# A change to a kernel

A Trainium2 kernel in Tile for eight cores. Each change is traced through the code before it is run; then its result is given, and at the end why.

## The inputs

From the reference program:

~~~python
kernel_name = 'mk_seq_postln_d1_jaxref_r4_756a73'
~~~

The reference program's inputs, by name, type and shape, before any split over the cores:

~~~text
L0_attn_batch: bfloat16 [16, 1024, 256]
L0_attn_W_qkv: bfloat16 [256, 768]
L0_attn_u_qkv: bfloat16 [768]
L0_attn_sigma_qkv: bfloat16 [1]
L0_attn_W_proj: bfloat16 [256, 256]
L0_attn_u_proj: bfloat16 [256]
L0_attn_sigma_proj: bfloat16 [1]
L0_ffn_weight_fp8: bfloat16 [256, 256]
L0_ffn_bias: bfloat16 [256]
L0_ffn_input_scale: bfloat16 [1]
L0_ffn_weight_scale: bfloat16 [1]
~~~

## The kernel

This version passes the check below. Parts that the changes do not touch are left out, as marked.

~~~python
import itertools
import numpy as np
import concourse.bass as bass
from concourse.kernels.custom_comms.mesh import tile_mesh_allgather_device
from concourse import mybir
from concourse.libnrt import PhysicalAddress, get_dma_mask_from_physical, logical_to_physical_core_id
F32 = mybir.dt.float32
BF16 = mybir.dt.bfloat16
I32 = mybir.dt.int32
ALU = mybir.AluOpType
ACTF = mybir.ActivationFunctionType
P = 128
D = 256
HEADS = 16
SEQ = 1024
NB = 2
NT = SEQ // P
EPS = 1e-5
CHUNKS = [(0, 0, 4), (1, 0, 4), (0, 4, 4), (1, 4, 2), (1, 6, 1), (1, 7, 1)]
CAPS = (1, 2, 2)
BANK = 512
def input_shard_spec():
    return {"L0_attn_batch": (("core_a", "core_b", "hbm"), None, None)}
def super_units(heads, qt0, nqt):
    units = []
    m = 2 if nqt == 4 else 4
    for i in range(0, len(heads), m):
        some = heads[i:i + m]
        full = [(h, kt, qt0 + j) for h in some for kt in range(qt0) for j in range(nqt)]
        rows = [[(h, qt0 + j, qt0 + q) for q in range(j, nqt)] for j in range(nqt) for h in some]
        if nqt == 4:
            rows = rows[0:2] + [rows[2] + rows[6], rows[3] + rows[7], rows[4] + rows[5]]
        stream = [blk for row in rows for blk in row] + full
        assert len(stream) % 4 == 0
        for c in range(0, len(stream), 4):
            segs = []
            for h, kt, qt in stream[c:c + 4]:
                if segs and segs[-1][0] == h and segs[-1][1] == kt and segs[-1][2] + segs[-1][3] == qt:
                    segs[-1][3] += 1
                else:
                    segs.append([h, kt, qt, 1])
            units.append(segs)
    return units
def kernel(tc, ins, outs):
# ... lines 45 to 52 left out
    with contextlib.ExitStack() as st:
        cpool = st.enter_context(tc.tile_pool(name="const", bufs=1))
        work = st.enter_context(tc.tile_pool(name="work", bufs=2))
        ppool = st.enter_context(tc.tile_pool(name="pp", bufs=9))
        spsum = st.enter_context(tc.tile_pool(name="spsum", bufs=1, space=bass.MemoryType.PSUM))
        mpsum = st.enter_context(tc.tile_pool(name="mpsum", bufs=3, space=bass.MemoryType.PSUM))
        xs = cpool.tile([P, NB * NT, D], BF16, name="xs")
        ident = cpool.tile([P, P], BF16, name="ident")
        par = cpool.tile([P, 8], F32, name="par")
        wqkv = cpool.tile([P, 2, 3 * D], BF16, name="wqkv")
        uq = cpool.tile([1, 3 * D], BF16, name="uq")
        wp = cpool.tile([P, 2, D], BF16, name="wp")
        up = cpool.tile([P, D], BF16, name="up")
        wf = cpool.tile([P, 2, D], BF16, name="wf")
        bias = cpool.tile([P, D], BF16, name="bias")
        scal = cpool.tile([P, 4], BF16, name="scal")
# ... lines 69 to 79 left out
        warm = cpool.tile([P, 1], F32, name="warm")
        nc.vector.memset(warm[:], 0.0)
        nc.scalar.activation(warm[:], warm[:], ACTF.Exp)
        ones = cpool.tile([P, P], F32, name="ones")
# ... lines 84 to 94 left out
        kT = cpool.tile([P, 8, 2, NB * SEQ], BF16, name="kT")
        flags = cpool.tile([P, 8, 1], F32, name="flags")
        recs = cpool.tile([P, NB * NT * HEADS], F32, name="recs")
        rec_pos = [0]
        zero = cpool.tile([P, 512], BF16, name="zero")
        nc.gpsimd.memset(zero[:], 0.0)
        kTz = kT[:].rearrange("p a g t -> p (a g) t")
        def clear_k(blk):
            kz = kT[:, :, 1, 0:512] if blk == 0 else kTz[:, :, blk * 512:(blk + 1) * 512]
            nc.sync.dma_start(out=kz, in_=zero[:].unsqueeze(1).to_broadcast([P, 8 if blk == 0 else 16, 512]))
        ones_b = cpool.tile([1, P], BF16, name="ones_b")
        nc.vector.memset(ones_b[:], 1.0)
        half = cpool.tile([P, 4], F32, name="half")
        nc.gpsimd.memset(half[:], 0.5)
        mhalf = cpool.tile([P, 4], F32, name="mhalf")
        nc.gpsimd.memset(mhalf[:], -0.5)
        xT = cpool.tile([P, 2, NB * SEQ], BF16, name="xT")
        qT = cpool.tile([P, 2, NB * SEQ], BF16, name="qT")
        v17 = cpool.tile([P, NB * NT, HEADS, 17], BF16, name="v17")
        nc.gpsimd.memset(v17[:, :, :, 16:17], 1.0)
        osb = cpool.tile([P, NB * NT, D], BF16, name="osb")
        every = [nc.dram_tensor(f"every{ci}", [P, 7, c[2], D], BF16) for ci, c in enumerate(CHUNKS)]
        def sigma(w, u, ncols, nm, pool, tag, act):
            wu = cpool.tile([P, 2], F32, name=f"wu_{nm}")
            for c in range(2):
                junk = work.tile([P, 3 * D], BF16, tag="junk", name="junk")
                nc.vector.scalar_tensor_tensor(
                    out=junk[:, :ncols], in0=w[:, c, :], scalar=1.0, in1=u,
                    op0=ALU.mult, op1=ALU.mult, accum_out=wu[:, c:c + 1])
            wub = cpool.tile([P, 2], BF16, name=f"wub_{nm}")
            nc.vector.tensor_copy(wub[:], wu[:])
            yield 2, 1.0, True
            nch = ncols // P
            ps = pool.tile([P, 512], F32, tag=tag, name="sig_ps")
            for j in range(nch):
                for c in range(2):
                    nc.tensor.matmul(ps[:, j:j + 1], lhsT=w[:, c, j * P:(j + 1) * P], rhs=wub[:, c:c + 1],
                                     start=(c == 0), stop=(c == 1))
            sq = cpool.tile([P, 2], F32, name=f"sq_{nm}")
            rsb = cpool.tile([P, 8], F32, name=f"rsb_{nm}")
            nc.vector.scalar_tensor_tensor(
                out=rsb[:, 6:8], in0=wub[:], scalar=1.0, in1=wub[:],
                op0=ALU.mult, op1=ALU.mult, accum_out=sq[:, 1:2])
            if act:
                nc.scalar.activation(rsb[:, :nch], ps[:, :nch], ACTF.Square, accum_out=sq[:, 0:1])
            else:
                nc.vector.tensor_copy(rsb[:, :nch], ps[:, :nch])
                nc.vector.scalar_tensor_tensor(
                    out=rsb[:, :nch], in0=rsb[:, :nch], scalar=1.0, in1=rsb[:, :nch],
                    op0=ALU.mult, op1=ALU.mult, accum_out=sq[:, 0:1])
            yield 1, 0.3, True
            tot = pool.tile([P, 512], F32, tag=tag, name="sig_tot")
            nc.tensor.matmul(tot[:, 0:2], lhsT=ones[:], rhs=sq[:], start=True, stop=True)
            r = cpool.tile([P, 1], F32, name=f"r_{nm}")
            nc.vector.reciprocal(r[:], tot[:, 0:1])
            if act:
                nc.vector.scalar_tensor_tensor(out=qsc[:], in0=tot[:, 1:2], scalar=sig2[:], in1=r[:], op0=ALU.mult, op1=ALU.mult)
            ratio = cpool.tile([P, 1], F32, name=f"ratio_{nm}")
            nc.vector.tensor_tensor(ratio[:], tot[:, 1:2], r[:], op=ALU.mult)
            rat[nm] = ratio
            yield 1, 0.3
        rat = {}
        def k_mm(blk, g, pool, tag):
            tok = slice(blk * 512, (blk + 1) * 512)
            kp = pool.tile([P, 512], F32, tag=tag, name="k_ps")
            for h in range(2):
                nc.tensor.matmul(kp[:], lhsT=wqkv[:, h, D + g * P:D + (g + 1) * P], rhs=xT[:, h, tok],
                                 start=(h == 0), stop=(h == 1))
            kf = work.tile([P, 512], BF16, tag="kf", name="kf", bufs=3)
            return kp, kf
        def k_mask(blk, g, kf, which):
            tok = slice(blk * 512, (blk + 1) * 512)
            for a in which:
                nc.vector.tensor_scalar(kT[:, a, g, tok], kf[:], par[:, a:a + 1], None, op0=ALU.mult)
        def q_mm(blk, g, pool, tag):
            tok = slice(blk * 512, (blk + 1) * 512)
            qp = pool.tile([P, 512], F32, tag=tag, name="q_ps")
            for h in range(2):
                nc.tensor.matmul(qp[:], lhsT=wqkv[:, h, g * P:(g + 1) * P], rhs=xT[:, h, tok],
                                 start=(h == 0), stop=(h == 1))
            return qp
        def q_ev(blk, g, qp):
            tok = slice(blk * 512, (blk + 1) * 512)
            nc.vector.tensor_scalar(qT[:, g, tok], qp[:], qsc[:], None, op0=ALU.mult)
        def v_part(blk, tt, pool, tag, act):
            t0 = blk * 4
            vp = pool.tile([P, 2, D], F32, tag=tag, name="v_ps")
            for t in range(2):
                a = (t0 + tt * 2 + t) * P
                for h in range(2):
                    nc.tensor.matmul(vp[:, t, :], lhsT=xT[:, h, a:a + P], rhs=wqkv[:, h, 2 * D:3 * D],
                                     start=(h == 0), stop=(h == 1))
            o, i = (v17[:, t0 + tt * 2:t0 + tt * 2 + 2, :, 0:16], vp[:].rearrange("p t (h e) -> p t h e", h=HEADS))
            if act:
                nc.scalar.activation(o, i, ACTF.Copy)
            else:
                nc.vector.tensor_copy(o, i)
        def kq_gen(blk, g):
            kp, kf = k_mm(blk, g, mpsum, "m")
            nc.vector.tensor_copy(kf[:], kp[:])
            yield 1, 0.65, True
            tok = slice(blk * 512, (blk + 1) * 512)
            for a in range(8):
                nc.sync.dma_start(out=kT[16 * a:16 * a + 16, a, g, tok], in_=kf[16 * a:16 * a + 16, :])
            q_ev(blk, g, q_mm(blk, g, mpsum, "m"))
            yield 1, 0.65, True
        def qkv_gen(blk):
            t0 = blk * 4
            tok = slice(blk * 512, (blk + 1) * 512)
            tp = mpsum.tile([P, 2, 512], BF16, tag="m", name="xt_ps")
            for h in range(2):
                for t in range(4):
                    nc.tensor.transpose(tp[:, h, t * P:(t + 1) * P], xs[:, t0 + t, h * P:(h + 1) * P], ident[:])
            for h in range(2):
                nc.vector.tensor_copy(xT[:, h, tok], tp[:, h, :])
            yield 2, 1.2, True
            for g in range(2):
                yield from kq_gen(blk, g)
            if blk == 2:
                clear_k(1)
                clear_k(3)
            for tt in range(2):
                v_part(blk, tt, mpsum, "m", False)
                yield 1, 0.6, True
        M_ALL = {mybir.EngineType.PE, mybir.EngineType.Activation, mybir.EngineType.DVE, mybir.EngineType.SP}
        order = st.enter_context(tc.manual_schedule(engines=M_ALL))
        clear_k(0)
        clear_k(2)
        ub = spsum.tile([P, 2, 512], F32, tag="s2", name="ub")
# ... lines 224 to 227 left out
        xt_a = spsum.tile([P, 2, 512], F32, tag="s1", name="xt_a")
        xt_b = spsum.tile([P, 1, 512], F32, tag="s0", name="xt_b")
        sg = sigma(wqkv, ub, 3 * D, "qkv", mpsum, "m", True)
        next(sg)
        for h, tpp in enumerate((xt_a, xt_b)):
# ... lines 233 to 235 left out
            if h == 0:
                nc.vector.tensor_copy(xT[:, h, 0:512], tv[:, 0:512])
            else:
                nc.scalar.activation(xT[:, h, 0:512], tv[:, 0:512], ACTF.Copy)
        kp0, kf0 = k_mm(0, 0, mpsum, "m")
        nc.scalar.activation(kf0[:], kp0[:], ACTF.Copy)
        next(sg)
        qp0 = xt_a[:, 1, :]
        for h in range(2):
            nc.tensor.matmul(qp0, lhsT=wqkv[:, h, 0:P], rhs=xT[:, h, 0:512], start=(h == 0), stop=(h == 1))
        k_mask(0, 0, kf0, (0, 1))
        sig2 = cpool.tile([P, 1], F32, name="sig2")
        qsc = cpool.tile([P, 1], F32, name="qsc")
        nc.gpsimd.tensor_tensor(sig2[:], scal[:, 0:1], scal[:, 0:1], op=ALU.mult)
        nc.gpsimd.tensor_scalar(sig2[:], sig2[:], 0.25, None, op0=ALU.mult)
        next(sg)
        nc.vector.tensor_scalar(qT[:, 0, 0:512], qp0, qsc[:], None, op0=ALU.mult)
        k_mask(0, 0, kf0, (2, 3, 4, 5, 6, 7))
        v_part(0, 0, mpsum, "m", False)
        def rest0():
            yield from kq_gen(0, 1)
        s12 = cpool.tile([P, 1], F32, name="s12")
        sc_f = cpool.tile([P, 4], F32, name="sc_f")
        inv_is = cpool.tile([P, 1], F32, name="inv_is")
        eps2 = cpool.tile([P, 1], F32, name="eps2")
        is2 = cpool.tile([P, 1], F32, name="is2")
        eis2 = cpool.tile([P, 1], F32, name="eis2")
        tail = [False]
        bias_z = cpool.tile([P, D], F32, name="bias_z")
        wfT = cpool.tile([P, 2, D], BF16, name="wfT")
        fsc = sc_f[:, 3:4]
        def prep():
            yield from sigma(wp, up[:], D, "proj", mpsum, "m", False)
            nc.vector.tensor_copy(sc_f[:], scal[:])
            r12 = cpool.tile([P, 1], F32, name="r12")
            root = cpool.tile([P, 1], F32, name="root12")
            nc.vector.tensor_tensor(r12[:], rat["qkv"][:], rat["proj"][:], op=ALU.mult)
            nc.gpsimd.tensor_tensor(root[:], r12[:], half[:, 0:1], op=ALU.pow)
            yield 1, 0.2
            nc.vector.scalar_tensor_tensor(out=s12[:], in0=root[:], scalar=sc_f[:, 0:1], in1=sc_f[:, 1:2], op0=ALU.mult, op1=ALU.mult)
            ais = cpool.tile([P, 1], F32, name="ais")
            nc.vector.scalar_tensor_tensor(out=ais[:], in0=sc_f[:, 2:3], scalar=-1.0, in1=sc_f[:, 2:3], op0=ALU.mult, op1=ALU.max)
            nc.vector.reciprocal(inv_is[:], ais[:])
            nc.vector.tensor_tensor(is2[:], ais[:], ais[:], op=ALU.mult)
            nc.vector.tensor_scalar(eis2[:], is2[:], EPS, None, op0=ALU.mult)
            nc.vector.scalar_tensor_tensor(out=eps2[:], in0=inv_is[:], scalar=EPS, in1=inv_is[:], op0=ALU.mult, op1=ALU.mult)
            nc.vector.tensor_scalar(bias_z[:], bias[:], inv_is[:], None, op0=ALU.mult)
            yield 0, 0.6, True
            wft_ps = mpsum.tile([P, 2, D], BF16, tag="m", name="wft_ps")
            for i in range(2):
                for o in range(2):
                    nc.tensor.transpose(wft_ps[:, i, o * P:(o + 1) * P], wf[:, o, i * P:(i + 1) * P], ident[:])
            nc.vector.tensor_copy(wfT[:], wft_ps[:])
            yield 1, 0.4
        class Chunk:
            pass
        def make_chunk(ci, b, qt0, nqt):
            ch = Chunk()
            ch.ci, ch.b, ch.qt0, ch.nqt = ci, b, qt0, nqt
            ch.attn = work.tile([P, 4, D], BF16, tag="attn", name="attn")
            hgs = [(0, 0), (0, 1), (1, 0), (1, 1)]
            per = {1: 4, 2: 2, 3: 2, 4: 1}[nqt]
            ch.supers = [hgs[i:i + per] for i in range(0, 4, per)]
            ch.units = []
            ch.avt = {}
            ch.left = {}
            for si, sup in enumerate(ch.supers):
                heads = [(g, a) for (g, sh) in sup for a in range(4 * sh, 4 * sh + 4)]
                us = super_units(heads, qt0, nqt)
                ch.units += [(si, u) for u in us]
                ch.left[si] = len(us)
            return ch
        class Grp:
            pass
        def emit_qk(G):
            ch = G.ch
            G.s_ps = spsum.tile([P, G.cap, 512], F32, tag="s%d" % G.slot, name="s_ps")
            for i, (si, segs) in enumerate(G.us):
                c0 = 0
                for ((g, a), kt, qlo, nq) in segs:
                    ktok = ch.b * SEQ + kt * P
                    qtok = ch.b * SEQ + qlo * P
                    nc.tensor.matmul(G.s_ps[:, i, c0:c0 + nq * P], lhsT=kT[:, a, g, ktok:ktok + P],
                                     rhs=qT[:, g, qtok:qtok + nq * P], start=True, stop=True)
                    c0 += nq * P
        def emit_exp(G):
            n = len(G.us)
            p_sb = ppool.tile([P, 2, 512], BF16, tag="p", name="p_sb")
            G.p_sb = p_sb
            nc.scalar.activation(p_sb[:, 0:n, :], G.s_ps[:, 0:n, :], ACTF.Exp)
            pos = []
            for i, (si, segs) in enumerate(G.us):
                c0 = 4 * i
                for (h, kt, qlo, nq) in segs:
                    if kt == qlo:
                        pos.append(c0)
                    c0 += nq
            pv = p_sb[:].rearrange("p c (j w) -> p (c j) w", w=P)
            while pos:
                n = 1
                if len(pos) > 1:
                    d = pos[1] - pos[0]
                    while n < len(pos) and pos[n] - pos[n - 1] == d:
                        n += 1
                v = pv[:, pos[0]:pos[n - 1] + 1:d, :] if n > 1 else pv[:, pos[0]:pos[0] + 1, :]
                nc.gpsimd.affine_select(out=v, in_=v, pattern=[[0, n], [1, P]],
                                        compare_op=ALU.is_ge, fill=0.0, base=0, channel_multiplier=-1)
                pos = pos[n:]
        def emit_av(G):
            ch = G.ch
            nqt, qt0, b = ch.nqt, ch.qt0, ch.b
            attn_v = ch.attn[:].rearrange("p t (g s x e) -> p t g s x e", g=2, s=2, x=4)
            done = 0.0
            for i, (si, segs) in enumerate(G.us):
                first = si not in ch.avt
                if first:
                    ch.avt[si] = mpsum.tile([P, nqt, len(ch.supers[si]), 4, 17], F32, tag="m", name="av_ps")
                av = ch.avt[si]
                ch.left[si] -= 1
                c0 = 0
                for bi, ((g, a), kt, qlo, nq) in enumerate(segs):
                    gi = ch.supers[si].index((g, a // 4))
                    for j in range(nq):
                        last = ch.left[si] == 0 and bi == len(segs) - 1 and j == nq - 1
                        nc.tensor.matmul(
                            av[:, qlo + j - qt0, gi, a % 4, :], lhsT=G.p_sb[:, i, c0:c0 + P],
                            rhs=v17[:, b * NT + kt, 8 * g + a, :],
                            start=first, stop=last, skip_group_check=True)
                        first = False
                        c0 += P
                if ch.left[si] == 0:
                    ng = len(ch.supers[si])
                    n0 = rec_pos[0]
                    rec_pos[0] += nqt * ng * 4
                    rec = recs[:, n0:n0 + nqt * ng * 4]
                    rv = rec.rearrange("p (t g r) -> p t g r", t=nqt, g=ng)
                    if ng == 4:
                        nc.vector.reciprocal(rv[:, 0], av[:, 0, :, :, 16])
                        nc.vector.tensor_tensor(
                            ch.attn[:, 0, :].rearrange("p (x e) -> p x e", e=16),
                            av[:, 0, :, :, 0:16].rearrange("p g x e -> p (g x) e"),
                            rec.unsqueeze(2).to_broadcast([P, 16, 16]), op=ALU.mult)
                        return 0.6
                    for gj, (gg, ss) in enumerate(ch.supers[si]):
                        nc.vector.reciprocal(rv[:, :, gj, :], av[:, :, gj, :, 16])
                        nc.vector.tensor_tensor(
                            attn_v[:, 0:nqt, gg, ss, :, :], av[:, :, gj, :, 0:16],
                            rv[:, :, gj, :].unsqueeze(3).to_broadcast([P, nqt, 4, 16]), op=ALU.mult)
                        done += 0.2 + 0.09 * nqt
            return done
        def post(ci, b, qt0, nqt, attn, exch=True):
            t0 = b * NT + qt0
            aT_ps = mpsum.tile([P, 2, 512], BF16, tag="m", name="aT_ps")
            for h in range(2):
                for t in range(nqt):
                    nc.tensor.transpose(aT_ps[:, h, t * P:(t + 1) * P], attn[:, t, h * P:(h + 1) * P], ident[:])
            aT = work.tile([P, 2, 256], BF16, tag="aT", name="aT", bufs=4)
            nc.vector.tensor_copy(aT[:, :, :nqt * P], aT_ps[:, :, :nqt * P])
            yield 2, 0.28 * nqt, True
            y = work.tile([P, 2, D], F32, tag="y", name="y", bufs=4)
            mv = work.tile([P, 4, 2], F32, tag="mv", name="mv", bufs=4)
            rstd = work.tile([P, 4], F32, tag="rstd", name="rstd", bufs=4)
            x1 = work.tile([P, 2, D], F32, tag="x1", name="x1", bufs=4)
            x1b = work.tile([P, 2, D], F32, tag="x1b", name="x1b", bufs=4)
            def norm_stats(src, extra):
                bss = []
                for t in range(nqt):
                    bs = work.tile([P, 6], F32, tag="bs", name="bs", bufs=8)
                    nc.vector.bn_stats(out=bs[:], in_=src[:, t, :])
                    bss.append(bs)
                    if t < nqt - 1:
                        yield 0, 0.4
                for t in range(nqt):
                    nc.vector.bn_aggr(out=mv[:, t, :], in_=bss[t][:])
                if tail[0]:
                    if extra:
                        nc.scalar.activation(rstd[:, :nqt], mv[:, :nqt, 1], ACTF.Sqrt, bias=eis2[:], scale=is2[:])
                    else:
                        nc.scalar.activation(rstd[:, :nqt], mv[:, :nqt, 1], ACTF.Sqrt, bias=eps2[:])
                    yield 2, 0.6
                    nc.vector.reciprocal(rstd[:, :nqt], rstd[:, :nqt])
                    return
                if extra:
                    nc.vector.tensor_scalar(rstd[:, :nqt], mv[:, :nqt, 1], EPS, is2[:], op0=ALU.add, op1=ALU.mult)
                else:
                    nc.vector.tensor_scalar(rstd[:, :nqt], mv[:, :nqt, 1], eps2[:], None, op0=ALU.add)
                nc.gpsimd.tensor_tensor(rstd[:, :nqt], rstd[:, :nqt], mhalf[:, :nqt], op=ALU.pow)
                yield 2, 0.6
            for tt in range(0, nqt, 2):
                n = min(2, nqt - tt)
                pj = mpsum.tile([P, 2, D], F32, tag="m", name="pj")
                for t in range(n):
                    for h in range(2):
                        nc.tensor.matmul(pj[:, t, :], lhsT=aT[:, h, (tt + t) * P:(tt + t + 1) * P], rhs=wp[:, h, :],
                                         start=(h == 0), stop=(h == 1))
                nc.vector.scalar_tensor_tensor(
                    out=y[:, tt:tt + n, :], in0=pj[:, :n, :], scalar=s12[:], in1=xs[:, t0 + tt:t0 + tt + n, :],
                    op0=ALU.mult, op1=ALU.add)
                yield 1, 0.33 * n, tt + 2 < nqt
            yield from norm_stats(y, True)
            xq = work.tile([P, 2, D], BF16, tag="xq", name="xq", bufs=4)
            pairs = [slice(t, min(t + 2, nqt)) for t in range(0, nqt, 2)]
            mags = [work.tile([P, 2, D], F32, tag="mag", name="mag", bufs=3) for _ in pairs]
            rqs = [work.tile([P, 2, D], F32, tag="rq", name="rq", bufs=3) for _ in pairs]
            for t in range(nqt):
                nc.vector.tensor_scalar(x1[:, t, :], y[:, t, :], mv[:, t, 0:1], rstd[:, t:t + 1],
                                        op0=ALU.subtract, op1=ALU.mult)
                if t % 2 == 1:
                    yield 0, 0.5
            for ts, mag in zip(pairs, mags):
                nn = ts.stop - ts.start
                nc.vector.tensor_scalar(mag[:, :nn, :].bitcast(I32), x1[:, ts, :].bitcast(I32), 0x7F800000, 0x00400000,
                                        op0=ALU.bitwise_and, op1=ALU.bitwise_or)
            yield 0, 0.7
            for ts, mag in zip(pairs, mags):
                nn = ts.stop - ts.start
                nc.vector.tensor_scalar(mag[:, :nn, :], mag[:, :nn, :], float(2 ** 20), 1.5 * 2 ** 14,
                                        op0=ALU.mult, op1=ALU.max)
            yield 0, 0.7
            for ts, mag, rq in zip(pairs, mags, rqs):
                nn = ts.stop - ts.start
                nc.vector.tensor_tensor(rq[:, :nn, :], x1[:, ts, :], mag[:, :nn, :], op=ALU.add)
                yield 0, 0.33 * nn
            for i, (ts, mag, rq) in enumerate(zip(pairs, mags, rqs)):
                nn = ts.stop - ts.start
                nc.vector.tensor_tensor(xq[:, ts, :], rq[:, :nn, :], mag[:, :nn, :], op=ALU.subtract)
                yield 0, 0.33 * nn
            for t in range(nqt):
                nc.vector.tensor_tensor(x1b[:, t, :], x1[:, t, :], bias_z[:], op=ALU.add)
                yield (1 if t == nqt - 1 else 0), 0.33, t == nqt - 1
            qT_ps = mpsum.tile([P, 2, 512], BF16, tag="m", name="qT_ps")
            for h in range(2):
                for t in range(nqt):
                    nc.tensor.transpose(qT_ps[:, h, t * P:(t + 1) * P], xq[:, t, h * P:(h + 1) * P], ident[:])
            xqT = work.tile([P, 2, 256], BF16, tag="xqT", name="xqT", bufs=4)
            nc.vector.tensor_scalar(xqT[:, :, :nqt * P], qT_ps[:, :, :nqt * P], 448.0, -448.0, op0=ALU.min, op1=ALU.max)
            yield 2, 0.28 * nqt, True
            for tt in range(0, nqt, 2):
                n = min(2, nqt - tt)
                fp = mpsum.tile([P, 2, D], F32, tag="m", name="fp")
                for t in range(n):
                    for h in range(2):
                        nc.tensor.matmul(fp[:, t, :], lhsT=xqT[:, h, (tt + t) * P:(tt + t + 1) * P], rhs=wfT[:, h, :],
                                         start=(h == 0), stop=(h == 1))
                nc.vector.scalar_tensor_tensor(
                    out=y[:, tt:tt + n, :], in0=fp[:, :n, :], scalar=fsc, in1=x1b[:, tt:tt + n, :],
                    op0=ALU.mult, op1=ALU.add)
                yield 1, 0.33 * n, tt + 2 < nqt
            yield from norm_stats(y, False)
            for t in range(nqt):
                nc.vector.tensor_scalar(osb[:, t0 + t, :], y[:, t, :], mv[:, t, 0:1], rstd[:, t:t + 1],
# ... lines 487 to 490 left out
        with tc.collective(replica_groups=[list(range(8))], shared_outs=[e[:] for e in every] + [flags[:]], sems=len(CHUNKS) + 1) as cc:
            def exchange(ci, b, qt0, nqt):
                t0 = b * NT + qt0
                sl = slice(t0, t0 + nqt)
                for arm in tc.SwitchCoreId([mybir.EngineType.Pool, mybir.EngineType.SP], n=128):
# ... lines 496 to 501 left out
                    else:
                        cc.wait_entry_barrier(synchronizes=[every[ci][:]])
                        total = sum(bin(get_dma_mask_from_physical(
                            logical_to_physical_core_id(base + r, arm.node_id_4), root.phys)).count("1") for r in range(1, 8))
                        cc.wait_inc(cc.sems[ci], total, acquire=[every[ci][:]])
                        nc.sync.dma_start(out=outv[0, b, :, qt0:qt0 + nqt, :], in_=osb[:, sl, :])
                        for t in range(nqt):
                            nc.sync.dma_start(out=outv[1:8, b, :, qt0 + t, :],
                                              in_=every[ci][:, :, t, :].rearrange("p r d -> r p d"))
            chunks = {}
            fill = []
            names = {}
            now = [0]
            def add(name, gen, pe=True):
                ent = [gen, now[0], name, pe]
                fill.append(ent)
                names[name] = ent
            budget = [0.0]
            pes = [0]
            def step(ent):
                try:
                    y_ = next(ent[0])
                    ent[1] = now[0] + 2 * y_[0]
                    ent[3] = len(y_) > 2 and y_[2]
                    budget[0] -= y_[1]
                    return True
                except StopIteration:
                    fill.remove(ent)
                    names.pop(ent[2], None)
                    return False
            def run_fill(width):
                budget[0] = min(budget[0] + width * 0.00075, 1.0)
                pes[0] = min(pes[0] + width / 1280, 1)
                while budget[0] > 0:
                    for ent in list(fill):
                        if ent[1] <= now[0] and (pes[0] >= 1 or not ent[3]):
                            pes[0] -= 1 if ent[3] else 0
                            step(ent)
                            break
                    else:
                        return
            def drain(name):
                while name in names:
                    step(names[name])
            seq = []
            for ci, (b, qt0, nqt) in enumerate(CHUNKS):
                chunks[ci] = ch = make_chunk(ci, b, qt0, nqt)
                for u in ch.units:
                    if seq and seq[-1].ch is ch and len(seq[-1].us) < seq[-1].cap:
                        seq[-1].us.append(u)
                    else:
                        G = Grp()
# ... lines 554 to 557 left out
            def qk(i):
                if i >= len(seq):
                    return
                G = seq[i]
                if G is not seq[0] and G.ch is not seq[i - 1].ch and G.ch.ci in need:
                    drain(need[G.ch.ci])
                if G.ch.ci == 0 and any(u[0] > 1 for u in G.us):
                    drain("rest0")
                emit_qk(G)
            add("rest0", rest0())
            add("qkv2", qkv_gen(2))
            add("qkv1", qkv_gen(1))
            add("qkv3", qkv_gen(3))
            AHEAD, LAG = 3, 3
            nbad = cpool.tile([P, 2], F32, name="nbad")
            mine = cpool.tile([P, 1], F32, name="mine")
            nrec = NB * NT * HEADS
            nlast = CHUNKS[-1][2] * HEADS
            def guard_early():
                for i, lo, hi in ((0, 0, nrec - nlast),):
                    lim = work.tile([P, 256], F32, tag="lim", name="lim")
                    nc.vector.tensor_scalar(lim[:, lo:hi], recs[:, lo:hi], 1e-20, 1e20, op0=ALU.max, op1=ALU.min)
                    yield 0, 0.1
                    nc.vector.scalar_tensor_tensor(out=lim[:, lo:hi], in0=lim[:, lo:hi], scalar=1.0, in1=recs[:, lo:hi],
                                                   op0=ALU.mult, op1=ALU.not_equal, accum_out=nbad[:, i:i + 1])
                    yield 0, 0.1
            def av_step(j):
                budget[0] -= emit_av(seq[j])
                pch = seq[j].ch
                if j + 1 < len(seq) and seq[j + 1].ch is not pch:
                    for o in range(0, pch.nqt, 2):
                        gen = post(pch.ci, pch.b, pch.qt0 + o, min(2, pch.nqt - o), pch.attn[:, o:, :], o + 2 >= pch.nqt)
                        if pch.ci == 0 and o == 0:
                            add("post0", itertools.chain(prep(), gen), False)
                        else:
                            add(f"post{pch.ci}_{o}", gen)
                            if pch.ci == 0:
                                fill[-1][1] = now[0] + 12
                        fill.insert(sum(e[2].startswith("post") for e in fill[:-1]), fill.pop())
                    if seq[j + 1].ch is seq[-1].ch:
                        add("guard0", guard_early(), False)
            for i in range(AHEAD):
                qk(i)
            for i, G in enumerate(seq):
                now[0] += len(G.us)
                emit_exp(G)
                qk(i + AHEAD)
                if i == 0:
                    v_part(0, 1, mpsum, "m", False)
                if i >= LAG:
                    av_step(i - LAG)
                if i < len(seq) - 3:
                    run_fill(len(G.us) * 512)
            for j in range(len(seq) - LAG, len(seq)):
                av_step(j)
            tail[0] = True
            def guard():
                for i, lo, hi in ((1, nrec - nlast, nrec),):
                    lim = work.tile([P, 256], F32, tag="lim", name="lim")
# ... lines 617 to 621 left out
                fps = mpsum.tile([P, 512], F32, tag="m", name="flag_ps")
# ... lines 623 to 626 left out
                cc.remote_dma_broadcast_einops(flags[:], mine[:], remote_sem=cc.sems[len(CHUNKS)], repeat="R p f -> S p R f")
                cc.wait_inc(cc.sems[len(CHUNKS)], 16, acquire=[flags[:]])
                yield 0, 0.1
            nc.scalar.activation(warm[:], ones[:, 0:1], ACTF.Sqrt)
# ... lines 631 to 637 left out
            fsum = cpool.tile([P, 1], F32, name="fsum")
            flag = cpool.tile([P, 1], I32, name="flag")
            nc.vector.tensor_reduce(fsum[:], flags[:, :, 0], axis=mybir.AxisListType.X, op=ALU.add)
            nc.vector.tensor_scalar(flag[:], fsum[:], 0.0, 1.0, op0=ALU.add, op1=ALU.min)
        def careful():
            tail[0] = False
            neg = cpool.tile([P, P], F32, name="neg")
# ... lines 645 to 647 left out
            for b in range(NB):
                for qt0 in (0, 4):
                    attn = work.tile([P, 4, D], BF16, tag="attn", name="attn")
                    for j in range(4):
# ... lines 652 to 654 left out
                        for h in range(HEADS):
                            g, a = h // 8, h % 8
                            sp = spsum.tile([P, 2, 512], F32, tag="s1", name="sp")
# ... lines 658 to 663 left out
                            mx = work.tile([P, 1], F32, tag="mx", name="mx")
                            nc.vector.tensor_reduce(mx[:], sf[:, 0:n], axis=mybir.AxisListType.X, op=ALU.max)
                            nc.vector.tensor_scalar(mx[:], mx[:], -1.0, None, op0=ALU.mult)
                            pr = ppool.tile([P, 2, 512], BF16, tag="p", name="pr")
                            pf = pr[:].rearrange("p c w -> p (c w)")
                            nc.scalar.activation(pf[:, 0:n], sf[:, 0:n], ACTF.Exp, bias=mx[:])
                            pt = spsum.tile([P, 8, P], BF16, tag="s0", name="pt")
                            for k in range(qt + 1):
                                nc.tensor.transpose(pt[:, k, :], pf[:, k * P:(k + 1) * P], ident[:])
                            pts = ppool.tile([P, 8, P], BF16, tag="p", name="pts")
                            nc.vector.tensor_copy(pts[:, 0:qt + 1, :], pt[:, 0:qt + 1, :])
                            ov = mpsum.tile([P, 512], F32, tag="m", name="ov")
# ... lines 676 to 678 left out
                            rc = work.tile([P, 1], F32, tag="rc", name="rc")
# ... lines 680 to 685 left out
        with tc.If(bad > 0):
            careful()
            all_o = nc.dram_tensor("all_o", [8, P, NB * NT, D], BF16)
            my_o = nc.dram_tensor("my_o", [P, NB * NT, D], BF16)
# ... lines 690 to 695 left out
~~~

## The check

Each version is built for the chip and then run in the instruction-level simulator with its race detector on. The run must end, and the outputs must be finite and agree with the reference within bounds. A version can fail by a data race, a semaphore race, a deadlock, NaN or inf, wrong values, a read of memory that it has not written, or a refusal by the build. The simulator fills memory that was never written with NaN and refuses most reads of bytes that still belong to an earlier tile. Tile gives a tile its slot at its first write; tiles of one tag take their slots in the order in which the code first writes them, while other ready work may be reordered; a deadlock over slots is found when the kernel is built. The race detector takes semaphore waits and drains, with what follows from them, as order. Queue order serves between TensorE's matmuls and transposes, except in the row-tile case below; on another engine it does not order a compute instruction's write after an earlier compute instruction's read, whatever the distance. It also counts as data races, when nothing orders them, two engines on one PSUM bank and 32-partition quadrant, reads included; two matmuls from different row tiles of one tiling mode into one bank and quadrant; and two Pool instructions in which different Q7 cores both read or both write the same 16 partitions, the cores being counted from each operand's start partition. A wait on an engine's compute instruction covers its earlier compute instructions. Most reads of SBUF or PSUM bytes last written under another tensor's name are refused, padding included.

## Change 1, to the kernel above

~~~diff
--- before.py
+++ after.py
@@ -1,4 +1,3 @@
-import itertools
 import numpy as np
 import concourse.bass as bass
 from concourse.kernels.custom_comms.mesh import tile_mesh_allgather_device
@@ -18,7 +17,9 @@
 EPS = 1e-5
 CHUNKS = [(0, 0, 4), (1, 0, 4), (0, 4, 4), (1, 4, 2), (1, 6, 1), (1, 7, 1)]
 CAPS = (1, 2, 2)
-BANK = 512
+PEW = "pe"
+PELAT = 1.2
+DVE_AHEAD = 0.9
 def input_shard_spec():
     return {"L0_attn_batch": (("core_a", "core_b", "hbm"), None, None)}
 def super_units(heads, qt0, nqt):
@@ -123,13 +124,14 @@
                     op0=ALU.mult, op1=ALU.mult, accum_out=wu[:, c:c + 1])
             wub = cpool.tile([P, 2], BF16, name=f"wub_{nm}")
             nc.vector.tensor_copy(wub[:], wu[:])
-            yield 2, 1.0, True
+            yield 0.2, 1.2, True
             nch = ncols // P
             ps = pool.tile([P, 512], F32, tag=tag, name="sig_ps")
             for j in range(nch):
                 for c in range(2):
                     nc.tensor.matmul(ps[:, j:j + 1], lhsT=w[:, c, j * P:(j + 1) * P], rhs=wub[:, c:c + 1],
                                      start=(c == 0), stop=(c == 1))
+            yield PEW
             sq = cpool.tile([P, 2], F32, name=f"sq_{nm}")
             rsb = cpool.tile([P, 8], F32, name=f"rsb_{nm}")
             nc.vector.scalar_tensor_tensor(
@@ -142,9 +144,10 @@
                 nc.vector.scalar_tensor_tensor(
                     out=rsb[:, :nch], in0=rsb[:, :nch], scalar=1.0, in1=rsb[:, :nch],
                     op0=ALU.mult, op1=ALU.mult, accum_out=sq[:, 0:1])
-            yield 1, 0.3, True
+            yield 0.2, 0.5, True
             tot = pool.tile([P, 512], F32, tag=tag, name="sig_tot")
             nc.tensor.matmul(tot[:, 0:2], lhsT=ones[:], rhs=sq[:], start=True, stop=True)
+            yield PEW
             r = cpool.tile([P, 1], F32, name=f"r_{nm}")
             nc.vector.reciprocal(r[:], tot[:, 0:1])
             if act:
@@ -152,7 +155,7 @@
             ratio = cpool.tile([P, 1], F32, name=f"ratio_{nm}")
             nc.vector.tensor_tensor(ratio[:], tot[:, 1:2], r[:], op=ALU.mult)
             rat[nm] = ratio
-            yield 1, 0.3
+            yield 0.2, 0.4
         rat = {}
         def k_mm(blk, g, pool, tag):
             tok = slice(blk * 512, (blk + 1) * 512)
@@ -184,20 +187,25 @@
                 for h in range(2):
                     nc.tensor.matmul(vp[:, t, :], lhsT=xT[:, h, a:a + P], rhs=wqkv[:, h, 2 * D:3 * D],
                                      start=(h == 0), stop=(h == 1))
+            yield PEW
             o, i = (v17[:, t0 + tt * 2:t0 + tt * 2 + 2, :, 0:16], vp[:].rearrange("p t (h e) -> p t h e", h=HEADS))
             if act:
                 nc.scalar.activation(o, i, ACTF.Copy)
             else:
                 nc.vector.tensor_copy(o, i)
+            yield 0.2, 0.7, True
         def kq_gen(blk, g):
             kp, kf = k_mm(blk, g, mpsum, "m")
+            yield PEW
             nc.vector.tensor_copy(kf[:], kp[:])
-            yield 1, 0.65, True
             tok = slice(blk * 512, (blk + 1) * 512)
             for a in range(8):
                 nc.sync.dma_start(out=kT[16 * a:16 * a + 16, a, g, tok], in_=kf[16 * a:16 * a + 16, :])
-            q_ev(blk, g, q_mm(blk, g, mpsum, "m"))
-            yield 1, 0.65, True
+            yield 0.2, 0.66, True
+            qp = q_mm(blk, g, mpsum, "m")
+            yield PEW
+            q_ev(blk, g, qp)
+            yield 0.2, 0.66, True
         def qkv_gen(blk):
             t0 = blk * 4
             tok = slice(blk * 512, (blk + 1) * 512)
@@ -205,17 +213,17 @@
             for h in range(2):
                 for t in range(4):
                     nc.tensor.transpose(tp[:, h, t * P:(t + 1) * P], xs[:, t0 + t, h * P:(h + 1) * P], ident[:])
+            yield PEW
             for h in range(2):
                 nc.vector.tensor_copy(xT[:, h, tok], tp[:, h, :])
-            yield 2, 1.2, True
+            yield 0.2, 1.2, True
             for g in range(2):
                 yield from kq_gen(blk, g)
             if blk == 2:
                 clear_k(1)
                 clear_k(3)
             for tt in range(2):
-                v_part(blk, tt, mpsum, "m", False)
-                yield 1, 0.6, True
+                yield from v_part(blk, tt, mpsum, "m", False)
         M_ALL = {mybir.EngineType.PE, mybir.EngineType.Activation, mybir.EngineType.DVE, mybir.EngineType.SP}
         order = st.enter_context(tc.manual_schedule(engines=M_ALL))
         clear_k(0)
@@ -240,6 +248,7 @@
         kp0, kf0 = k_mm(0, 0, mpsum, "m")
         nc.scalar.activation(kf0[:], kp0[:], ACTF.Copy)
         next(sg)
+        next(sg)
         qp0 = xt_a[:, 1, :]
         for h in range(2):
             nc.tensor.matmul(qp0, lhsT=wqkv[:, h, 0:P], rhs=xT[:, h, 0:512], start=(h == 0), stop=(h == 1))
@@ -249,9 +258,11 @@
         nc.gpsimd.tensor_tensor(sig2[:], scal[:, 0:1], scal[:, 0:1], op=ALU.mult)
         nc.gpsimd.tensor_scalar(sig2[:], sig2[:], 0.25, None, op0=ALU.mult)
         next(sg)
+        next(sg)
         nc.vector.tensor_scalar(qT[:, 0, 0:512], qp0, qsc[:], None, op0=ALU.mult)
         k_mask(0, 0, kf0, (2, 3, 4, 5, 6, 7))
-        v_part(0, 0, mpsum, "m", False)
+        for _ in v_part(0, 0, mpsum, "m", False):
+            pass
         def rest0():
             yield from kq_gen(0, 1)
         s12 = cpool.tile([P, 1], F32, name="s12")
@@ -271,7 +282,7 @@
             root = cpool.tile([P, 1], F32, name="root12")
             nc.vector.tensor_tensor(r12[:], rat["qkv"][:], rat["proj"][:], op=ALU.mult)
             nc.gpsimd.tensor_tensor(root[:], r12[:], half[:, 0:1], op=ALU.pow)
-            yield 1, 0.2
+            yield 1.8, 0.3
             nc.vector.scalar_tensor_tensor(out=s12[:], in0=root[:], scalar=sc_f[:, 0:1], in1=sc_f[:, 1:2], op0=ALU.mult, op1=ALU.mult)
             ais = cpool.tile([P, 1], F32, name="ais")
             nc.vector.scalar_tensor_tensor(out=ais[:], in0=sc_f[:, 2:3], scalar=-1.0, in1=sc_f[:, 2:3], op0=ALU.mult, op1=ALU.max)
@@ -280,13 +291,14 @@
             nc.vector.tensor_scalar(eis2[:], is2[:], EPS, None, op0=ALU.mult)
             nc.vector.scalar_tensor_tensor(out=eps2[:], in0=inv_is[:], scalar=EPS, in1=inv_is[:], op0=ALU.mult, op1=ALU.mult)
             nc.vector.tensor_scalar(bias_z[:], bias[:], inv_is[:], None, op0=ALU.mult)
-            yield 0, 0.6, True
+            yield 0.2, 1.0, True
             wft_ps = mpsum.tile([P, 2, D], BF16, tag="m", name="wft_ps")
             for i in range(2):
                 for o in range(2):
                     nc.tensor.transpose(wft_ps[:, i, o * P:(o + 1) * P], wf[:, o, i * P:(i + 1) * P], ident[:])
+            yield PEW
             nc.vector.tensor_copy(wfT[:], wft_ps[:])
-            yield 1, 0.4
+            yield 0.2, 0.4
         class Chunk:
             pass
         def make_chunk(ci, b, qt0, nqt):
@@ -305,6 +317,8 @@
                 ch.units += [(si, u) for u in us]
                 ch.left[si] = len(us)
             return ch
+        class Ent:
+            pass
         class Grp:
             pass
         def emit_qk(G):
@@ -390,8 +404,9 @@
                 for t in range(nqt):
                     nc.tensor.transpose(aT_ps[:, h, t * P:(t + 1) * P], attn[:, t, h * P:(h + 1) * P], ident[:])
             aT = work.tile([P, 2, 256], BF16, tag="aT", name="aT", bufs=4)
+            yield PEW
             nc.vector.tensor_copy(aT[:, :, :nqt * P], aT_ps[:, :, :nqt * P])
-            yield 2, 0.28 * nqt, True
+            yield 0.2, 0.07 + 0.13 * nqt, True
             y = work.tile([P, 2, D], F32, tag="y", name="y", bufs=4)
             mv = work.tile([P, 4, 2], F32, tag="mv", name="mv", bufs=4)
             rstd = work.tile([P, 4], F32, tag="rstd", name="rstd", bufs=4)
@@ -403,8 +418,7 @@
                     bs = work.tile([P, 6], F32, tag="bs", name="bs", bufs=8)
                     nc.vector.bn_stats(out=bs[:], in_=src[:, t, :])
                     bss.append(bs)
-                    if t < nqt - 1:
-                        yield 0, 0.4
+                    yield 0, 0.335
                 for t in range(nqt):
                     nc.vector.bn_aggr(out=mv[:, t, :], in_=bss[t][:])
                 if tail[0]:
@@ -412,7 +426,7 @@
                         nc.scalar.activation(rstd[:, :nqt], mv[:, :nqt, 1], ACTF.Sqrt, bias=eis2[:], scale=is2[:])
                     else:
                         nc.scalar.activation(rstd[:, :nqt], mv[:, :nqt, 1], ACTF.Sqrt, bias=eps2[:])
-                    yield 2, 0.6
+                    yield 0.6, 0.1
                     nc.vector.reciprocal(rstd[:, :nqt], rstd[:, :nqt])
                     return
                 if extra:
@@ -420,7 +434,7 @@
                 else:
                     nc.vector.tensor_scalar(rstd[:, :nqt], mv[:, :nqt, 1], eps2[:], None, op0=ALU.add)
                 nc.gpsimd.tensor_tensor(rstd[:, :nqt], rstd[:, :nqt], mhalf[:, :nqt], op=ALU.pow)
-                yield 2, 0.6
+                yield 1.8, 0.45
             for tt in range(0, nqt, 2):
                 n = min(2, nqt - tt)
                 pj = mpsum.tile([P, 2, D], F32, tag="m", name="pj")
@@ -428,10 +442,11 @@
                     for h in range(2):
                         nc.tensor.matmul(pj[:, t, :], lhsT=aT[:, h, (tt + t) * P:(tt + t + 1) * P], rhs=wp[:, h, :],
                                          start=(h == 0), stop=(h == 1))
+                yield PEW
                 nc.vector.scalar_tensor_tensor(
                     out=y[:, tt:tt + n, :], in0=pj[:, :n, :], scalar=s12[:], in1=xs[:, t0 + tt:t0 + tt + n, :],
                     op0=ALU.mult, op1=ALU.add)
-                yield 1, 0.33 * n, tt + 2 < nqt
+                yield 0, 0.13 + 0.27 * n
             yield from norm_stats(y, True)
             xq = work.tile([P, 2, D], BF16, tag="xq", name="xq", bufs=4)
             pairs = [slice(t, min(t + 2, nqt)) for t in range(0, nqt, 2)]
@@ -440,36 +455,37 @@
             for t in range(nqt):
                 nc.vector.tensor_scalar(x1[:, t, :], y[:, t, :], mv[:, t, 0:1], rstd[:, t:t + 1],
                                         op0=ALU.subtract, op1=ALU.mult)
-                if t % 2 == 1:
-                    yield 0, 0.5
+                if t % 2 == 1 or t == nqt - 1:
+                    yield 0, 0.33 * nqt
             for ts, mag in zip(pairs, mags):
                 nn = ts.stop - ts.start
                 nc.vector.tensor_scalar(mag[:, :nn, :].bitcast(I32), x1[:, ts, :].bitcast(I32), 0x7F800000, 0x00400000,
                                         op0=ALU.bitwise_and, op1=ALU.bitwise_or)
-            yield 0, 0.7
+            yield 0, 0.07 + 0.13 * nqt
             for ts, mag in zip(pairs, mags):
                 nn = ts.stop - ts.start
                 nc.vector.tensor_scalar(mag[:, :nn, :], mag[:, :nn, :], float(2 ** 20), 1.5 * 2 ** 14,
                                         op0=ALU.mult, op1=ALU.max)
-            yield 0, 0.7
+            yield 0, 0.07 + 0.13 * nqt
             for ts, mag, rq in zip(pairs, mags, rqs):
                 nn = ts.stop - ts.start
                 nc.vector.tensor_tensor(rq[:, :nn, :], x1[:, ts, :], mag[:, :nn, :], op=ALU.add)
-                yield 0, 0.33 * nn
+                yield 0, 0.07 + 0.27 * nn
             for i, (ts, mag, rq) in enumerate(zip(pairs, mags, rqs)):
                 nn = ts.stop - ts.start
                 nc.vector.tensor_tensor(xq[:, ts, :], rq[:, :nn, :], mag[:, :nn, :], op=ALU.subtract)
-                yield 0, 0.33 * nn
+                yield 0, 0.07 + 0.27 * nn
             for t in range(nqt):
                 nc.vector.tensor_tensor(x1b[:, t, :], x1[:, t, :], bias_z[:], op=ALU.add)
-                yield (1 if t == nqt - 1 else 0), 0.33, t == nqt - 1
+                yield 0.1, 0.33, t == nqt - 1
             qT_ps = mpsum.tile([P, 2, 512], BF16, tag="m", name="qT_ps")
             for h in range(2):
                 for t in range(nqt):
                     nc.tensor.transpose(qT_ps[:, h, t * P:(t + 1) * P], xq[:, t, h * P:(h + 1) * P], ident[:])
             xqT = work.tile([P, 2, 256], BF16, tag="xqT", name="xqT", bufs=4)
+            yield PEW
             nc.vector.tensor_scalar(xqT[:, :, :nqt * P], qT_ps[:, :, :nqt * P], 448.0, -448.0, op0=ALU.min, op1=ALU.max)
-            yield 2, 0.28 * nqt, True
+            yield 0.2, 0.07 + 0.13 * nqt, True
             for tt in range(0, nqt, 2):
                 n = min(2, nqt - tt)
                 fp = mpsum.tile([P, 2, D], F32, tag="m", name="fp")
@@ -477,10 +493,11 @@
                     for h in range(2):
                         nc.tensor.matmul(fp[:, t, :], lhsT=xqT[:, h, (tt + t) * P:(tt + t + 1) * P], rhs=wfT[:, h, :],
                                          start=(h == 0), stop=(h == 1))
+                yield PEW
                 nc.vector.scalar_tensor_tensor(
                     out=y[:, tt:tt + n, :], in0=fp[:, :n, :], scalar=fsc, in1=x1b[:, tt:tt + n, :],
                     op0=ALU.mult, op1=ALU.add)
-                yield 1, 0.33 * n, tt + 2 < nqt
+                yield 0, 0.13 + 0.27 * n
             yield from norm_stats(y, False)
             for t in range(nqt):
                 nc.vector.tensor_scalar(osb[:, t0 + t, :], y[:, t, :], mv[:, t, 0:1], rstd[:, t:t + 1],
@@ -511,31 +528,41 @@
             chunks = {}
             fill = []
             names = {}
-            now = [0]
+            now = [0.0]
             def add(name, gen, pe=True):
-                ent = [gen, now[0], name, pe]
+                ent = Ent()
+                ent.gen, ent.name, ent.ready, ent.pe, ent.wait = gen, name, now[0], pe, False
                 fill.append(ent)
                 names[name] = ent
-            budget = [0.0]
-            pes = [0]
+            dve = [0.0]
             def step(ent):
                 try:
-                    y_ = next(ent[0])
-                    ent[1] = now[0] + 2 * y_[0]
-                    ent[3] = len(y_) > 2 and y_[2]
-                    budget[0] -= y_[1]
-                    return True
+                    y_ = next(ent.gen)
                 except StopIteration:
                     fill.remove(ent)
-                    names.pop(ent[2], None)
-                    return False
-            def run_fill(width):
-                budget[0] = min(budget[0] + width * 0.00075, 1.0)
-                pes[0] = min(pes[0] + width / 1280, 1)
-                while budget[0] > 0:
-                    for ent in list(fill):
-                        if ent[1] <= now[0] and (pes[0] >= 1 or not ent[3]):
-                            pes[0] -= 1 if ent[3] else 0
+                    names.pop(ent.name, None)
+                    dve[0] = max(dve[0], now[0]) + 0.4
+                    return
+                if y_ is PEW:
+                    ent.wait, ent.pe, ent.ready = True, False, now[0] + PELAT
+                else:
+                    ent.wait = False
+                    dve[0] = max(dve[0], now[0]) + y_[1]
+                    ent.ready = dve[0] + y_[0]
+                    ent.pe = len(y_) > 2 and y_[2]
+            def run_fill():
+                pe_done = False
+                while True:
+                    waiting = any(e.wait for e in fill)
+                    for ent in sorted(fill, key=lambda e: not e.wait):
+                        if "prep" in names and ent.name.startswith("post"):
+                            continue
+                        if ent.pe:
+                            if not waiting and not pe_done and ent.ready <= now[0] + 0.4:
+                                pe_done = True
+                                step(ent)
+                                break
+                        elif ent.ready <= max(now[0], dve[0]) and dve[0] < now[0] + DVE_AHEAD:
                             step(ent)
                             break
                     else:
@@ -566,6 +593,7 @@
                 emit_qk(G)
             add("rest0", rest0())
             add("qkv2", qkv_gen(2))
+            add("prep", prep(), False)
             add("qkv1", qkv_gen(1))
             add("qkv3", qkv_gen(3))
             AHEAD, LAG = 3, 3
@@ -582,32 +610,30 @@
                                                    op0=ALU.mult, op1=ALU.not_equal, accum_out=nbad[:, i:i + 1])
                     yield 0, 0.1
             def av_step(j):
-                budget[0] -= emit_av(seq[j])
+                ev = emit_av(seq[j])
+                if ev:
+                    dve[0] = max(dve[0], now[0] + 0.9) + ev
                 pch = seq[j].ch
                 if j + 1 < len(seq) and seq[j + 1].ch is not pch:
                     for o in range(0, pch.nqt, 2):
                         gen = post(pch.ci, pch.b, pch.qt0 + o, min(2, pch.nqt - o), pch.attn[:, o:, :], o + 2 >= pch.nqt)
-                        if pch.ci == 0 and o == 0:
-                            add("post0", itertools.chain(prep(), gen), False)
-                        else:
-                            add(f"post{pch.ci}_{o}", gen)
-                            if pch.ci == 0:
-                                fill[-1][1] = now[0] + 12
-                        fill.insert(sum(e[2].startswith("post") for e in fill[:-1]), fill.pop())
+                        add(f"post{pch.ci}_{o}", gen)
+                        fill.insert(sum(e.name.startswith("post") for e in fill[:-1]), fill.pop())
                     if seq[j + 1].ch is seq[-1].ch:
                         add("guard0", guard_early(), False)
             for i in range(AHEAD):
                 qk(i)
             for i, G in enumerate(seq):
-                now[0] += len(G.us)
+                now[0] += 0.426 * len(G.us) + 0.05
                 emit_exp(G)
                 qk(i + AHEAD)
                 if i == 0:
-                    v_part(0, 1, mpsum, "m", False)
+                    for _ in v_part(0, 1, mpsum, "m", False):
+                        pass
                 if i >= LAG:
                     av_step(i - LAG)
                 if i < len(seq) - 3:
-                    run_fill(len(G.us) * 512)
+                    run_fill()
             for j in range(len(seq) - LAG, len(seq)):
                 av_step(j)
             tail[0] = True
~~~

### Trace

1. The diff, in order.
- The `itertools` import and `BANK` go; `PEW`, `PELAT` and `DVE_AHEAD` are added.
- `sigma`, `v_part`, `kq_gen`, `qkv_gen`, `prep` and `post` gain `yield PEW` between PE writes to an `mpsum` tile (tag "m", 3 slots) and the evacuation; yield costs change.
- `v_part` becomes a generator; two `next(sg)` are added.
- `prep` becomes its own fill entry, no longer chained before `post0`.
- `step`, `run_fill` and `av_step` get a new clock (`now`, `dve`), and so a new emission order under `manual_schedule`. Shapes, operands and explicit semaphores stay.

2. Does `sg` still advance enough? `sigma` now yields five times: after `wub`, after `ps` matmuls, after `sq`, after `tot`, after `ratio`. The calls are one early, two after `kf0`, two after `sig2`. The fifth runs the `qsc` write and `rat[nm] = ratio`. `sig2` and `qsc` exist before it, and `qT[:, 0, 0:512]` reads `qsc` after it. Count right.

3. Is any `v_part` call left unconsumed? Printed callers are `for _ in v_part(0, 0, ...)`, `for _ in v_part(0, 1, ...)` and `yield from v_part(...)`. All run to the end, so `v17` is written. `kq_gen` is reached only by `yield from`.

4. PSUM slots: can a PE write wait for a slot whose evacuation is emitted later? A suspended entry holds one tile. `run_fill` starts PE work only under `if not waiting and not pe_done`, so one entry waits at most. The current `av_ps` holds a second. A `drain` ignores `waiting`, but emits each of its own evacuations before its next tile; it needs the third. When a new `av_ps` starts, the old one's reciprocal and multiply were emitted at `ch.left[si] == 0`. So held tiles are one av, one waiting, one new: 3 of 3, and the slot reused always has its release earlier in order. No cycle in the main loop.

5. Ordering hazard: `clear_k(1)` and `clear_k(3)` are emitted inside `qkv2`, after its second `kq_gen`. They zero kT blocks 1 and 3, which `qkv1` and `qkv3` fill by `nc.sync.dma_start(out=kT[16 * a...`. Another entry may take the PE turn while `qkv2` is not ready. If `qkv1` emits its first kT DMAs before the clear, K is wiped. Groups are taken as 1, 2, 2 units, following `CAPS` (the assigning lines are left out).
- i=0, now 0.476: `rest0` k matmul (ready 1.676); `prep` first step, dve 1.676.
- i=1, 1.378: `rest0` evacuates; `qkv2` transposes.
- i=3, 2.756: `qkv2` evacuates (dve 3.956); `rest0` q matmul.
- i=4, 3.658: `rest0` evacuates; `prep` does `ps`.
- i=6: `prep` evacuates; `rest0` ends, consuming the PE turn. i=7, 5.938: `qkv2` k0.
- i=8: the av of super 0 (10 units) adds 0.56, dve about 8.30, blocking until i=10, 8.218, when `qkv2` evacuates k0 and `prep` does `tot`.
- i=12: `prep` evacuates; `qkv2` q0. i=13, 10.498: `prep` steps, `qkv2` evacuates with ready 11.658 beyond 10.898, so `qkv1` gets its transposes.
- i=16, 12.778: `qkv1` copies xT, ready 14.26; `qkv2` takes k1.

6. Continuing.
- i=17, 13.680: `qkv2` evacuates k1, ready 14.92; `qkv1` at 14.26 exceeds 14.08; `qkv3`, ready 0, takes its transposes.
- i=19, 15.058: `qkv3` evacuates; `qkv2` at 14.92 is within 15.458 and precedes `qkv1` in `fill`, so it takes q1.
- i=20: an av adds, dve 17.48, nothing steps.
- i=21: `qk(24)` is chunk 1's first group (40 units are 24 groups). Chunk 1 reads token block 2, so `drain(need[...])` should finish `qkv2`; `need` is among the left-out lines. The drain emits the q1 evacuation, both clears and both v parts.

At that point `qkv1` and `qkv3` have only transposed and written xT. Their first kT DMAs come later, so each clear precedes the block's fill. The margin is one PE turn, but the emission order is fixed when the kernel is built, so it does not vary.

7. Are `s12`, `bias_z`, `is2`, `eps2`, `wfT` written before `post` reads? `run_fill` skips posts while `"prep" in names`. `prep` reached its last PE stage (ready 15.92) by i=18, and post0 is added at i=26. With `qkv2` gone, `prep` is first in `fill` and ends early in chunk 1. `rat["qkv"]` was set before the loop. Closed by that skip.

8. Does holding posts back starve the `attn` tag (2 slots)? Chunk 2's first attn write needs chunk 0's transposes emitted. Chunk 1 has 40 units, about 19 us, and posts sit first in `fill`. Chunk 2 has 104 units, chunk 3 44, chunk 4 28. Each earlier chunk's first PE steps fall well inside the next one.

9. Can `mag` or `rq` (3 slots) or `y`, `x1` (4) be exhausted? Between the mag steps the yields have latency 0, so an entry stays ready; only an entry earlier in `fill`, or a waiting one, overtakes it. Each chunk adds at most two posts, at roughly 7 us of DVE each. Up to two overlapping pairs fit 4 slots. Three nested mags fit 3; a fourth would need four posts near that phase together.

10. Are rows in `norm_stats` still valid? The extra yield falls after `bn_stats` and before `bn_aggr` on the same `bss`; `bs` has 8 slots and two per post. The x1 yield for nqt=1 adds nothing read early. Pool's `pow` and DVE's reads are ordered by Tile's tracking.

11. `guard0` is still added when chunk 4's av is emitted, so recs up to `nrec - nlast` are written. No endless loop shows: printed DVE steps raise `dve` towards `now + DVE_AHEAD`, and PE steps are one per call.

12. The tail: lines 631 to 637 are left out. If they step entries in turn, several could each hold an "m" tile across `PEW`. Chunk 5's 32 units give post4 about 14 us to end, so post5 and the guard are the likely entries, within 3 slots. This cannot be closed fully. Left-out uses of `ent[...]` or of `step`'s result would also matter, and are not guessed.

13. Weighing: no certain fault shows. The riskiest access is the kT fill of blocks 1 and 3 against `clear_k`, closed by the fill order with `qkv2` ahead and `drain(need[G.ch.ci])` at chunk 1. Next is slot deadlock, closed by `if not waiting and not pe_done`. The forecast is a pass, with deadlock in the tail and wrong values from a mis-ordered clear as the residual risks.

Verdict before the run: it passes the check (chance of passing: 77 in 100).

### Result

The version passed the check.

## Why change 1 passed

A near version read memory that it had not written, or went out of bounds:

~~~text
concourse.bass_interp.WorkerFailure: Worker process crashed during simulation: 1 (exit code 1), 2 (exit code 1), 3 (exit code 1), 4 (exit code 1), 5 (exit code 1), 6 (exit code 1), 7 (exit code 1), 8 (exit code 1)
Worker 1 raised RuntimeError: Attempt to read data for sbuf tensor s12_234 (id: 40) accessed memory that's uninitialized
(The other workers' errors are in this exception's `raised`, and on stderr.)
~~~

From that version to this one:

~~~diff
--- before.py
+++ after.py
@@ -1,3 +1,2 @@
-import itertools
 import numpy as np
 import concourse.bass as bass
@@ -557,4 +556,6 @@
                     waiting = any(e.wait for e in fill)
                     for ent in sorted(fill, key=lambda e: not e.wait):
+                        if "prep" in names and ent.name.startswith("post"):
+                            continue
                         if ent.pe:
                             if not waiting and not pe_done and ent.ready <= now[0] + 0.4:
@@ -593,4 +594,5 @@
             add("rest0", rest0())
             add("qkv2", qkv_gen(2))
+            add("prep", prep(), False)
             add("qkv1", qkv_gen(1))
             add("qkv3", qkv_gen(3))
@@ -616,10 +618,5 @@
                     for o in range(0, pch.nqt, 2):
                         gen = post(pch.ci, pch.b, pch.qt0 + o, min(2, pch.nqt - o), pch.attn[:, o:, :], o + 2 >= pch.nqt)
-                        if pch.ci == 0 and o == 0:
-                            add("post0", itertools.chain(prep(), gen), False)
-                        else:
-                            add(f"post{pch.ci}_{o}", gen)
-                            if pch.ci == 0:
-                                fill[-1].ready = now[0] + 5.0
+                        add(f"post{pch.ci}_{o}", gen)
                         fill.insert(sum(e.name.startswith("post") for e in fill[:-1]), fill.pop())
                     if seq[j + 1].ch is seq[-1].ch:
~~~

The easiest break is `prep()` against `post`. `prep` alone writes `s12`, `is2`, `eis2`, `eps2`, `bias_z` and `wfT`; `post` first meets `s12` in `scalar=s12[:]` after its projection.

The near version ran `prep` only inside `itertools.chain(prep(), gen)`, which orders it before that one half of chunk 0. The other half, `post0_2`, had only `fill[-1].ready = now[0] + 5.0`: a guess at time, not an order. `prep` needs two PE turns, plus 1.8 after the `pow`, before `s12`. In `run_fill` `post0_2` could be emitted first, and the run reports `s12_234` uninitialised. That `post0_2` is the reader is likely; the message does not name the instruction.

The rule comes from the message and the check: a read emitted before any write finds uninitialised memory. Tile's dependency tracking cannot order a read after a write emitted later.

This version adds `prep` as its own entry before the loop and skips posts in `run_fill` while `"prep" in names`, an order by name whatever the clock. By hand count `s12` is emitted at i = 18, while chunk 0's posts are added at i = 26. The kernel before the change had the same chain and protected its second half by the delay `now[0] + 12` in its own clock units.

On a chip. No chip run of this version is shown, and a pass in the simulator leaves that open.

The trace in hindsight. Step 7 decided it: it lists `s12` among the bytes and closes on the skip line. Step 13 ranks `clear_k` and the slots above that, though the near run failed on `s12`.

Step 8: "about 19 us"; at 0.426 per unit and 0.05 per group, 40 units in 24 groups give 18.24. Step 9: "roughly 7 us of DVE each"; the printed yields for two tiles, with 0.4 at the end, sum to 7.84. Neither changes a conclusion. Step 12: "about 14 us" counts all of chunk 5. `post4_0` is added at that chunk's third group and `run_fill` is not called for the last three, which leaves about 10 by the same clock and grouping, so `post4_0` may also be open in the tail.

The clock in steps 5 and 6 recounts correctly, given groups of 1, 2, 2. That grouping, `need` (step 6) and the tail (step 12) rest on left-out lines; steps 8 and 9 rest partly on estimates. The pass settles those doubts for this schedule in the simulator only.

To carry over. When a change rewrites the clock that interleaves generators, check that each value one generator writes for several others is ordered by an explicit condition on its completion; chaining it before one reader and delaying another leaves the second open.
